# A change to a kernel

A Trainium2 kernel in raw Bass. Each change is traced through the code before it is run; then its result is given, and at the end why.

## The inputs

From the reference program:

~~~python
kernel_name = 'mk_macaron_d1_jaxref_r4_acb5e0'
_drawn_inputs = setup_inputs
def setup_inputs(seed: int=0):
    np.random.seed(seed)
    _w = jnp.asarray
    def _L0_attn_setup():
        import jax, jax.numpy as jnp
        import numpy as np
        B, S, D, H = (2, 512, 256, 16)
        DK = D // H
        NEG = -65504.0
        key = jax.random.key(seed)
        ks = jax.random.split(key, 5)
        scale = 1.0 / np.sqrt(D)
        return {'x': jax.random.normal(ks[0], (B, S, D), dtype=jnp.float32), 'W_q': jax.random.normal(ks[1], (D, D), dtype=jnp.float32) * scale, 'W_k': jax.random.normal(ks[2], (D, D), dtype=jnp.float32) * scale, 'W_v': jax.random.normal(ks[3], (D, D), dtype=jnp.float32) * scale, 'W_o': jax.random.normal(ks[4], (D, D), dtype=jnp.float32) * scale}
    _L0_attn_in = _L0_attn_setup()
    def _L0_ffn_setup():
        import jax, jax.numpy as jnp
        import numpy as np
        B, S, D = (4, 1024, 256)
        H = 1024
        RH = 256
        E = 16
        K = 2
        NS = 1
        def _swiglu(x, w1, w2, w3):
            return jax.nn.silu(x @ w1) * (x @ w2) @ w3
        key = jax.random.key(seed)
        ks = jax.random.split(key, 9)
        s = 0.02
        return {'x': jax.random.normal(ks[0], (B, S, D), dtype=jnp.float32), 'router_w': jax.random.normal(ks[1], (D, E), dtype=jnp.float32) * s, 'expert_bias': jnp.zeros((E,), dtype=jnp.float32), 'shared_w1': jax.random.normal(ks[2], (NS, D, H), dtype=jnp.float32) * s, 'shared_w2': jax.random.normal(ks[3], (NS, D, H), dtype=jnp.float32) * s, 'shared_w3': jax.random.normal(ks[4], (NS, H, D), dtype=jnp.float32) * s, 'routed_w1': jax.random.normal(ks[5], (E, D, RH), dtype=jnp.float32) * s, 'routed_w2': jax.random.normal(ks[6], (E, D, RH), dtype=jnp.float32) * s, 'routed_w3': jax.random.normal(ks[7], (E, RH, D), dtype=jnp.float32) * s}
    _L0_ffn_in = _L0_ffn_setup()
    _d = {'L0_attn_x': _L0_attn_in['x'], 'L0_attn_W_q': _L0_attn_in['W_q'], 'L0_attn_W_k': _L0_attn_in['W_k'], 'L0_attn_W_v': _L0_attn_in['W_v'], 'L0_attn_W_o': _L0_attn_in['W_o'], 'L0_ffn_router_w': _L0_ffn_in['router_w'], 'L0_ffn_expert_bias': _L0_ffn_in['expert_bias'], 'L0_ffn_shared_w1': _L0_ffn_in['shared_w1'], 'L0_ffn_shared_w2': _L0_ffn_in['shared_w2'], 'L0_ffn_shared_w3': _L0_ffn_in['shared_w3'], 'L0_ffn_routed_w1': _L0_ffn_in['routed_w1'], 'L0_ffn_routed_w2': _L0_ffn_in['routed_w2'], 'L0_ffn_routed_w3': _L0_ffn_in['routed_w3']}
    _x0 = _d['L0_attn_x']
    _d['L0_attn_x'] = jax.random.normal(jax.random.fold_in(jax.random.key(seed), 1), (8, 512, 256), dtype=_x0.dtype)
    del _x0
    return _d
def setup_inputs(seed=0):
    import zlib
    import numpy as np
    out = dict(_drawn_inputs(seed))
    spreads = {'L0_ffn_expert_bias': (0.0, 0.54)}
    factors = {'L0_ffn_router_w': 5.86,
     'L0_ffn_routed_w1': 4.339,
     'L0_ffn_routed_w2': 4.295,
     'L0_ffn_routed_w3': 4.292}
    for name, (base, spread) in spreads.items():
        noise = np.random.default_rng([zlib.crc32(name.encode()), seed]).standard_normal(out[name].shape)
        drawn = base * np.exp(spread * noise) if base else spread * noise
        out[name] = jnp.asarray(drawn.astype(out[name].dtype))
    for name, factor in factors.items():
        out[name] = (out[name] * factor).astype(out[name].dtype)
    return out
~~~

## The kernel

This version passes the check below. Parts that the changes do not touch are left out, as marked.

~~~python
import math
from contextlib import ExitStack
import concourse.bass as bass
from concourse import mybir
P = 128
F32 = mybir.dt.float32
F32R = mybir.dt.float32r
BF16 = mybir.dt.bfloat16
I32 = mybir.dt.int32
U32 = mybir.dt.uint32
ALU = mybir.AluOpType
ACT = mybir.ActivationFunctionType
AX = mybir.AxisListType
CT = 4
CHUNK = CT * P
EPS = 1e-5
TOPK = 2
class Shapes:
    def __init__(self, x, router_w, shared_w1, routed_w1):
        self.B, self.S, self.D = x.shape
        self.T = self.B * self.S
        self.NT = self.T // P
        self.NC = self.T // CHUNK
        self.KD = self.D // P
        self.E = router_w.shape[1]
        self.RH = routed_w1.shape[2]
        self.KR = self.RH // P
        self.SH = shared_w1.shape[-1]
        self.JS = self.SH // P
        most = (self.T * TOPK + self.E * (P - 1)) // P
        self.NB = -(-most // 4) * 4
        assert self.S == CHUNK and self.D % P == 0 and self.RH == self.D
class Mem:
    def __init__(self, nc, ctx, tag=""):
        self.nc, self.ctx, self.tag = nc, ctx, tag
    def sb(self, name, shape, dt=F32):
        return self.ctx.enter_context(self.nc.sbuf_tensor(self.tag + name, shape, dt))
    def ps(self, name, shape, dt=F32):
        return self.ctx.enter_context(self.nc.psum_tensor(self.tag + name, shape, dt))
    def sem(self, name):
        return self.nc.alloc_semaphore(self.tag + name)
    def sems(self, name, n):
        return [self.sem(f"{name}{i}") for i in range(n)]
def setup(nc, z, g, dram):
    with ExitStack() as ctx:
# ... lines 46 to 49 left out
        KD, E = z.KD, z.E
        @block.gpsimd
        def _(pool):
            n = [0]
            def done(ins):
                n[0] += 1
                ins.then_inc(made, 1)
                pool.wait_ge(made, n[0])
            done(nc.gpsimd.memset(g.ident[:], 0.0))
            done(nc.gpsimd.affine_select(out=g.ident[:], in_=g.ident[:], compare_op=ALU.not_equal, fill=1.0,
                                         base=0, pattern=[[-1, P]], channel_multiplier=1))
            done(nc.gpsimd.memset(g.before[:], 1.0))
            done(nc.gpsimd.affine_select(out=g.before[:], in_=g.before[:], compare_op=ALU.is_gt, fill=0.0,
                                         base=0, pattern=[[1, P]], channel_multiplier=-1))
            done(nc.gpsimd.memset(g.ones[:], 1.0))
            done(nc.gpsimd.memset(g.zero[:], 0.0))
# ... lines 66 to 74 stand in the diff
        def _(sp):
            n = 0
            def load(dst, src):
                nonlocal n
                sp.dma_start(dst, src).then_inc(loaded, 16)
                n += 16
            load(g.rw[:], dram.router_w.rearrange("(k p) e -> p k e", p=P))
            load(g.bias[:], dram.expert_bias.rearrange("(o e) -> o e", o=1).to_broadcast([P, E]))
            sp.wait_ge(loaded, n)
def norm_first(nc, z, g, dram, x_src):
    with ExitStack() as ctx:
        m = Mem(nc, ctx, "nf_")
        x = m.sb("x", [P, z.NT * z.D])
# ... lines 88 to 95 left out
        x_in = m.sems("x_in", 2)
# ... lines 97 to 105 left out
        xn_out = m.sems("xn_out", 2)
        block = ctx.enter_context(nc.Block())
        @block.sync
        def _(sp):
            def load(c, u):
                sp.dma_start(x[:, bass.ds(c * (CT * z.D), CT * z.D)].rearrange("p (t d) -> p t d", d=z.D),
                             x_src[bass.ds(c * CHUNK, CHUNK), :].rearrange("(t p) d -> p t d", p=P)
                             ).then_inc(x_in[u], 16)
            def store(c, c2, u, more):
                sp.wait_ge(normed, c + 1)
                sp.sem_inc(g.held, 1)
                sp.dma_start(dram.xn[bass.ds(c * CHUNK, CHUNK), :].rearrange("(t p) d -> p t d", p=P), xn[:, u]
                             ).then_inc(xn_out[u], 16)
                if more:
                    sp.wait_ge(x_in[u], c2 * 16 + 32)
                    sp.sem_inc(g.held, 1)
                    load(c + 4, u)
                sp.wait_ge(xnT_in, c + 1)
                sp.sem_inc(g.held, 1)
                sp.dma_start(dram.xnT[:, :, bass.ds(c * CHUNK, CHUNK)], xnT[:, u]).then_inc(xn_out[u], 16)
# ... lines 126 to 130 left out
            with sp.Fori(0, z.NC // 2 - 2) as c2:
                for u in range(2):
                    store(c2 * 2 + u, c2, u, True)
            for c in range(z.NC - 4, z.NC):
                store(c, c // 2, c % 2, False)
            for u in range(2):
                sp.wait_ge(xn_out[u], 32 * (z.NC // 2))
        @block.vector
        def _(dve):
            def tile(c, t):
                return x[:, bass.ds(c * (CT * z.D) + t * z.D, z.D)]
            def moments(c, c2, u):
# ... lines 143 to 146 left out
                dve.sem_inc(g.held, 1)
# ... lines 148 to 150 left out
            def normalize(c, c2, u, first):
# ... lines 152 to 154 left out
                for t in range(CT):
                    ins = nc.vector.tensor_scalar(xn[:, u, t, :], tile(c, t), mv[:, u, t, 0:1],
                                                  rstd[:, u, t:t + 1], ALU.subtract, ALU.mult)
                ins.then_inc(normed, 1)
            def logits(c):
                dve.wait_ge(logit, c + 1)
                nc.vector.tensor_copy(g.logits[:, bass.ds(c * (CT * z.E), CT * z.E)],
                                      psL[:, 0:CT * z.E]).then_inc(logit_in, 1)
# ... lines 163 to 170 left out
            with dve.Fori(1, z.NC // 2 - 1) as c2:
                for u in range(2):
                    chunk(c2 * 2 + u, c2, u, False)
            chunk(z.NC - 2, z.NC // 2 - 1, 0, False)
            normalize(z.NC - 1, z.NC // 2 - 1, 1, False)
            logits(z.NC - 3)
            logits(z.NC - 2)
            logits(z.NC - 1)
        @block.gpsimd
        def _(pool):
            with pool.Fori(0, z.NC // 2) as c2:
                for u in range(2):
                    c = c2 * 2 + u
                    pool.wait_ge(var, c + 1)
                    nc.gpsimd.tensor_tensor(veps[:, u, :], mv[:, u, :, 1], g.eps[:, 0:CT], ALU.add).then_inc(eps_in, 1)
# ... lines 186 to 188 left out
        def _(pe):
# ... lines 190 to 198 left out
            def route(c, u, first):
# ... lines 200 to 202 left out
                for t in range(CT):
                    for k in range(z.KD):
                        ins = pe.matmul(psL[:, t * z.E:(t + 1) * z.E], xnT[:, u, k, t * P:(t + 1) * P],
# ... lines 206 to 210 left out
            with pe.Fori(1, z.NC // 2) as c2:
# ... lines 212 to 214 left out
            route(z.NC - 1, 1, False)
        @block.scalar
        def _(act):
# ... lines 218 to 225 left out
            with act.Fori(1, z.NC // 2) as c2:
                for u in range(2):
                    chunk(c2 * 2 + u, c2, u, False)
def feed_forward(nc, z, g, dram, tag, x_src, fill, out):
    KD, KR, E, NT, RH = z.KD, z.KR, z.E, z.NT, z.RH
    TE = NT * E
    NB, NC = z.NB, z.NC
    BEHIND = NC - 3
    with ExitStack() as ctx:
        m = Mem(nc, ctx, tag)
        ew12 = m.sb("ew12", [P, E, KD, 2 * RH])
        ew3 = m.sb("ew3", [P, E, KR, z.D])
        ewf = ew12[:].rearrange("p e k n -> p (e k n)")
        used = [0]
        def early(shape):
            at, n = used[0], math.prod(shape)
            used[0] += n
            axes = dict(zip("abc", shape))
            names = " ".join(axes)
            return ewf[:, at:at + n].rearrange(f"p ({names}) -> p {names}", **axes)
        raw12 = early([KD, 2, z.SH])
        raw3 = early([z.JS, z.D])
        sw12 = m.sb("sw12", [P, 2, KD, 2, z.SH], F32R)
        sw3 = m.sb("sw3", [P, 2, z.JS, z.D], F32R)
# ... lines 250 to 255 left out
        score, sel, tmp, one1, one2 = (early([NT, E]) for _ in range(5))
        count, upto = early([E, NT]), early([E, NT])
        both = m.sb("both", [P, NT, E], BF16)
        top = m.sb("top", [P, 6, NT])
        small = m.sb("small", [P, 8, E])
        small_i = m.sb("small_i", [P, 2, E], I32)
# ... lines 262 to 269 stand in the diff
        yr = xq[:, 0:2].rearrange("p u t d -> p (u t) d")
        assert used[0] <= E * KD * 2 * RH and KD * CHUNK == 4 * z.D and CHUNK == 2 * RH
        GS = 4
        GW = CT * TOPK * z.D
        yg = ewf[:, 0:GS * GW].rearrange("p (s t k d) -> p s t k d", s=GS, t=CT, k=TOPK)
        acc = ewf[:, GS * GW:GS * GW + 2 * CT * z.D].rearrange("p (u t d) -> p u t d", u=2, t=CT)
        xb0 = GS * GW + 2 * CT * z.D
        xb = ewf[:, xb0:xb0 + (NC - BEHIND) * CT * z.D].rearrange("p (u t d) -> p u t d", u=NC - BEHIND, t=CT)
# ... lines 278 to 280 left out
        psR, psC = bank[6], bank[7]
        rUp, rTx, rTh, rY = bank[0:2], bank[2], bank[3], bank[4:6]
        sw_in = m.sems("sw_in", 6)
# ... lines 284 to 290 left out
        xr_ld = m.sems("xr_ld", 2)
        sh_st = m.sems("sh_st", 2)
# ... lines 293 to 305 left out
        sh_done = m.sem("sh_done")
        xb_ld = m.sems("xb_ld", NC - BEHIND)
        xq_ld = m.sems("xq_ld", 4)
        scat = m.sems("scat", 4)
        all_scat = m.sem("all_scat")
        xs_ld = m.sems("xs_ld", 4)
# ... lines 312 to 314 left out
        rs_done = m.sem("rs_done")
        rh_done = m.sem("rh_done")
        th_done = m.sem("th_done")
        hT_ev = m.sem("hT_ev")
        dn_done = m.sem("dn_done")
# ... lines 320 to 331 stand in the diff
            assert (NB // 4 - 2) % 3 == 0
            with eng.Fori(0, (NB // 4 - 2) // 3) as turn:
                for part in range(3):
                    for r in range(4):
                        body(turn * 3 + (part + 1), r, lambda lag: True)
            for n in range(NB - 4, LAST + 1):
                body(n // 4, n % 4, lambda lag, n=n: 0 <= n - lag < NB)
        def chunks_before(eng, body):
            for c in range(BEHIND):
                body(c, c // 2, c % 2, c == 0, False)
        def chunks_behind(eng, body):
            for c in range(BEHIND, NC):
                body(c, c // 2, c % 2, c == BEHIND, c == NC - 1)
        HALF = z.SH // 2
        cols = [(w, h) for h in range(2) for w in range(2)]
        PIECES = ([(raw12[:, :, w, h * HALF:(h + 1) * HALF], sw12[:, :, :, w, h * HALF:(h + 1) * HALF])
                   for w, h in cols]
                  + [(raw3[:, h * (z.JS // 2):(h + 1) * (z.JS // 2)], sw3[:, :, h * (z.JS // 2):(h + 1) * (z.JS // 2)])
                     for h in range(2)])
        @block.sync
        def _(sp):
            def load_x(c):
                sp.dma_start(rawx[:], dram.xnT[:, :, bass.ds(c * CHUNK, CHUNK)]).then_inc(rawx_ld, 16)
            def load_res(c, u):
                sp.dma_start(xr[:, u], x_src[bass.ds(c * CHUNK, CHUNK), :].rearrange("(t p) d -> p t d", p=P)
                             ).then_inc(xr_ld[u], 16)
            def store(c, u):
                sp.wait_ge(sh_done, c * 4 + 8)
                sp.sem_inc(g.held, 1)
                sp.dma_start(dram.sh[bass.ds(c * CHUNK, CHUNK), :].rearrange("(t p) d -> p t d", p=P), xr[:, u]
                             ).then_inc(sh_st[u], 16)
            load_x(0)
            wsrc = [w.rearrange("(k p) n -> p k n", p=P) for w in (dram.shared_w1, dram.shared_w2, dram.shared_w3)]
            for i, (w, h) in enumerate(cols):
                sp.dma_start(PIECES[i][0], wsrc[w][:, :, h * HALF:(h + 1) * HALF]).then_inc(sw_in[i], 16)
            for h in range(2):
                sp.dma_start(PIECES[4 + h][0], wsrc[2][:, h * (z.JS // 2):(h + 1) * (z.JS // 2), :]
# ... lines 369 to 373 left out
            PER = E // (BEHIND - 1)
            assert PER * (BEHIND - 1) == E
            def load_expert(e):
                for dst, src in ((ew12[:, e, :, 0:RH], dram.routed_w1), (ew12[:, e, :, RH:], dram.routed_w2),
                                 (ew3[:, e], dram.routed_w3)):
                    sp.dma_start(dst, src[e].rearrange("(k p) n -> p k n", p=P)).then_inc(ew_in, 16)
            def fetch(q, r):
# ... lines 381 to 390 stand in the diff
                if c == 2:
# ... lines 392 to 397 stand in the diff
                    sp.wait_ge(sh_st[c % 2], c // 2 * 16)
                    load_res(c, c % 2)
            sp.wait_ge(x_lo, BEHIND + 1)
            sp.wait_ge(all_scat, 1)
            for r in range(4):
                fetch(0, r)
            store(BEHIND - 1, (BEHIND - 1) % 2)
# ... lines 405 to 413 stand in the diff
                sp.dma_start(xb[:, i], x_src[bass.ds((BEHIND + i) * CHUNK, CHUNK), :].rearrange("(t p) d -> p t d", p=P)
                             ).then_inc(xb_ld[i], 16)
            for u in range(2):
                sp.wait_ge(sh_st[u], 16 * ((BEHIND + 1 - u) // 2))
            def load_acc(c, u):
                sp.dma_start(acc[:, u], dram.sh[bass.ds(c * CHUNK, CHUNK), :].rearrange("(t p) d -> p t d", p=P)
                             ).then_inc(acc_ld[u], 16)
# ... lines 421 to 442 stand in the diff
        def _(pool):
            for i, (raw, parts) in enumerate(PIECES[2:]):
                pool.wait_ge(w_hi, i + 3)
                nc.gpsimd.tensor_tensor(parts[:, 1], raw, parts[:, 0], ALU.subtract).then_inc(w_lo, 1)
            HT = CT // 2
            NH = NT // HT
            def load(h):
                pool.dma_start(xq[:, h % 4], dram.xn[bass.ds(h * HT * P, HT * P), :].rearrange("(t p) d -> p t d", p=P)
                               ).then_inc(xq_ld[h % 4], 16)
            def send(h):
                pool.wait_ge(xq_ld[h % 4], 16 * (h // 4 + 1))
                pool.sem_inc(g.held, 1)
                for t in range(HT):
                    for k in range(TOPK):
                        at = TOPK * (h * HT + t) + k
                        nc.gpsimd.indirect_dma_start(
                            dram.xs, bass.IndirectOffsetOnAxis(ap=g.slot[:, at:at + 1], axis=0),
                            xq[:, h % 4, t, :], None).then_inc(scat[h % 4], 16)
            per = 16 * HT * TOPK
            for h in range(4):
                load(h)
            if fill:
                for b0 in range(0, NB, 8):
                    pool.dma_start(dram.xs[b0 * P:(b0 + 8) * P, :].rearrange("(b p) d -> p b d", p=P),
                                   g.zero[:].rearrange("p (o d) -> p o d", o=1).to_broadcast([P, 8, z.D])
                                   ).then_inc(g.filled, 16)
                pool.wait_ge(g.filled, 16 * (NB // 8))
                pool.sem_inc(g.held, 1)
            pool.wait_ge(placed, 1)
            pool.sem_inc(g.held, 1)
            for h in range(NH):
                send(h)
                if h >= 1 and h + 3 < NH:
                    pool.wait_ge(scat[(h - 1) % 4], per * ((h - 1) // 4 + 1))
                    load(h + 3)
# ... lines 478 to 502 stand in the diff
                act.wait_ge(rawx_ld, c * 16 + 16)
                nc.scalar.copy(xparts[:, u, 0], rawx[:]).then_inc(x_hi, 1)
            nc.scalar.activation(score.rearrange("p t e -> p (t e)"), g.logits[:], ACT.Sigmoid).then_inc(scored, 1)
            split_x(0, 0)
            for i, (raw, parts) in enumerate(PIECES):
                act.wait_ge(sw_in[i], 16)
                nc.scalar.copy(parts[:, 0], raw).then_inc(w_hi, 1)
            def chunk(c, c2, u, fresh, last):
                for j in range(z.JS):
                    n = c * z.JS + j
# ... lines 513 to 519 left out
            act.sem_inc(xT_ev, 1)
            def step(q, r, has):
                i = q * 4 + r
                if has(0):
                    act.wait_ge(rup_done, i + 3)
                    nc.scalar.activation(silr[:, r % 2, :], rUp[r % 2][:, 0:RH], ACT.Silu).then_inc(rs_done, 1)
# ... lines 526 to 535 left out
        def _(dve):
            dve.sem_inc(h_done, 2)
            dve.sem_inc(sh_done, 4)
            n = [0]
            def link(ins):
                n[0] += 1
                ins.then_inc(rt, 1)
                dve.wait_ge(rt, n[0])
            v = nc.vector
            over_t = lambda a: a.rearrange("p (o e) -> p o e", o=1).to_broadcast([P, NT, E])
            over_e = lambda a: a.rearrange("p (t o) -> p t o", o=1).to_broadcast([P, NT, E])
# ... lines 547 to 549 left out
            def largest(k):
                link(v.tensor_reduce(top[:, k, :], sel, AX.X, ALU.max))
                link(v.tensor_tensor(tmp, sel, over_e(top[:, k, :]), ALU.is_equal))
            def first_of(k, one):
                link(v.tensor_tensor(tmp, tmp, over_t(g.rev[:]), ALU.mult))
                link(v.tensor_reduce(top[:, 2 + k, :], tmp, AX.X, ALU.max))
                link(v.tensor_tensor(one, over_t(g.rev[:]), over_e(top[:, 2 + k, :]), ALU.is_equal))
            def biased():
                dve.wait_ge(scored, 1)
                link(v.tensor_tensor(sel, score, over_t(g.bias[:]), ALU.add))
                largest(0)
            def without_first():
                link(v.scalar_tensor_tensor(sel, one1, -3.0e38, sel, ALU.mult, ALU.add))
                largest(1)
            def second():
                first_of(1, one2)
                link(v.tensor_tensor(both[:], one1, one2, ALU.add))
                dve.sem_inc(picked, 1)
            def gates(k, one):
                link(v.tensor_tensor(tmp, score, one, ALU.mult))
                link(v.tensor_reduce(top[:, 4 + k, :], tmp, AX.X, ALU.add))
                link(v.tensor_scalar(g.gate[:, :, k], top[:, 4 + k, :], 0.5, None, ALU.mult))
            def tile_counts():
                dve.wait_ge(ranked, 1)
                link(v.tensor_copy(count, psC[:, :].rearrange("p (t e) -> p e t", e=E)))
                link(v.tensor_tensor_scan(upto.rearrange("p e t -> p (e t)"), g.keep[:].rearrange("p e t -> p (e t)"),
                                          count.rearrange("p e t -> p (e t)"), 0.0, ALU.mult, ALU.add))
            def expert_blocks():
                link(v.tensor_scalar(small[:, 0, :], upto[:, :, NT - 1], float(P - 1), None, ALU.add))
                link(v.tensor_copy(small_i[:, 0, :], small[:, 0, :]))
                link(v.tensor_single_scalar(small_i[:, 1, :], small_i[:, 0, :], int(math.log2(P)),
                                            ALU.logical_shift_right))
                link(v.tensor_copy(small[:, 1, :], small_i[:, 1, :]))
                link(v.memset(small[:, 2, :], 1.0))
                link(v.tensor_tensor_scan(small[:, 3, :], small[:, 2, :], small[:, 1, :], 0.0, ALU.mult, ALU.add))
                link(v.tensor_tensor(small[:, 4, :], small[:, 3, :], small[:, 1, :], ALU.subtract))
                link(v.tensor_scalar(small[:, 5, :], small[:, 4, :], float(P), None, ALU.mult))
            def ranks():
                link(v.tensor_tensor(upto, upto, count, ALU.subtract))
                link(v.tensor_tensor(upto, upto, small[:, 5, :].rearrange("p (e o) -> p e o", o=1)
                                     .to_broadcast([P, E, NT]), ALU.add))
                link(v.tensor_tensor(sel, psR[:, :].rearrange("p (t e) -> p t e", e=E),
                                     upto.rearrange("p e t -> p t e"), ALU.add))
            def slots():
                for k, one in enumerate((one1, one2)):
                    link(v.tensor_tensor(tmp, sel, one, ALU.mult))
# ... lines 596 to 604 stand in the diff
                link(v.tensor_copy(bexp_i[:], bexp[:]))
            def residual(c):
                if c < BEHIND:
                    dve.wait_ge(xr_ld[c % 2], c // 2 * 16 + 16)
                    rows = xr[:, c % 2]
                else:
                    dve.wait_ge(xb_ld[c - BEHIND], 16)
                    if c == NC - 1:
                        dve.wait_ge(summed, NC)
                    rows = xb[:, c - BEHIND]
                for t in range(CT):
                    if t % 2 == 0:
                        dve.wait_ge(o_done, c * CT + t + 2)
                    v.scalar_tensor_tensor(rows[:, t, :], psO[t], 0.5, rows[:, t, :],
                                           ALU.mult, ALU.add).then_inc(sh_done, 1)
            def routing(n):
# ... lines 621 to 638 left out
                elif n in (11, 12):
                    gates(n - 11, (one1, one2)[n - 11])
                    if n == 12:
                        dve.sem_inc(weighed, 1)
            def chunk(c, c2, u, fresh, last):
                for j in range(z.JS):
                    n = c * z.JS + j
                    dve.wait_ge(s_done, n + 1)
                    dve.wait_ge(b_done, n + 1)
                    v.tensor_tensor(hid[:, j % 2], sil[:, j % 2, :], psB[j % 2][:, :], ALU.mult).then_inc(h_done, 1)
                    dve.wait_ge(h_hi, n + 1)
                    v.tensor_tensor(hparts[:, j % 2, 1], hid[:, j % 2], hparts[:, j % 2, 0], ALU.subtract
                                    ).then_inc(h_lo, 1)
                    if j == 0 and not fresh:
                        residual(c - 1)
                    if j == 3 and not last:
# ... lines 655 to 660 stand in the diff
            COMBINE_AT = {FIRST_HALF[c] + k: (c, k) for c in range(NC) for k in range(TOPK)}
            def combine(c, k):
                base = acc[:, c % 2] if c < BEHIND else xb[:, c - BEHIND]
                if k == 0:
                    if c < BEHIND:
                        dve.wait_ge(acc_ld[c % 2], c // 2 * 16 + 16)
                    else:
# ... lines 668 to 675 stand in the diff
                    ins = v.scalar_tensor_tensor(base[:, t, :], yg[:, c % GS, t, k, :],
                                                 g.gate[:, c * CT + t:c * CT + t + 1, k], base[:, t, :],
                                                 ALU.mult, ALU.add)
                    if k == 0:
                        ins.then_inc(mid, 1)
                if k == 1:
                    ins.then_inc(summed, 1)
            low_x(0, 0)
            for i, (raw, parts) in enumerate(PIECES[:2]):
                dve.wait_ge(w_hi, i + 1)
                v.tensor_tensor(parts[:, 1], raw, parts[:, 0], ALU.subtract).then_inc(w_lo01, 1)
            chunks_before(dve, chunk)
            residual(BEHIND - 1)
# ... lines 689 to 696 stand in the diff
                    dve.wait_ge(th_done, i)
                    v.tensor_copy(hrT[:, (r - 1) % 2, :], rTh[:, 0:KR * P]).then_inc(hT_ev, 1)
                if has(0):
                    dve.wait_ge(rs_done, i + 1)
                    v.tensor_tensor(hr[:, r % 2, :], silr[:, r % 2, :], rUp[r % 2][:, RH:2 * RH], ALU.mult
                                    ).then_inc(rh_done, 1)
# ... lines 703 to 709 stand in the diff
            residual(NC - 1)
        @block.tensor
        def _(pe):
            pe.sem_inc(tx_done, 4)
            pe.sem_inc(rup_done, 2)
            def rank():
                pe.wait_ge(picked, 1)
# ... lines 717 to 722 stand in the diff
                for w, ps, sem in ((0, psA, a_done), (1, psB, b_done)):
                    if first and j == 0:
                        pe.wait_ge(w_lo01, w + 1)
                    if first and j == z.JS // 2:
                        pe.wait_ge(w_lo, w + 1)
# ... lines 728 to 734 left out
            def down(c, j, first):
                n = c * z.JS + j
                if first and j % (z.JS // 2) == 0:
                    pe.wait_ge(w_lo, 3 + j // (z.JS // 2))
                pe.wait_ge(h_hi, n + 1)
                for t in range(CT):
                    if j == 0 and t % 2 == 0:
                        pe.wait_ge(sh_done, c * CT + t + 2)
# ... lines 743 to 746 left out
                for t in range(CT):
                    ins = pe.matmul(psO[t], hparts[:, j % 2, 1, t * P:(t + 1) * P], sw3[:, 0, j, :],
                                    start=False, stop=(j == z.JS - 1), skip_group_check=True)
                    if j == z.JS - 1:
                        ins.then_inc(o_done, 1)
            def chunk(c, c2, u, fresh, last):
                pe.wait_ge(x_lo, c + 1)
                for j in range(z.JS):
                    up(c, u, j, fresh)
                    if j > 0:
# ... lines 757 to 764 stand in the diff
            pe.wait_ge(ew_in, 3 * 16 * E)
            w12 = ewf
            w3 = ew3[:].rearrange("p e k n -> p (e k n)")
            def turn_x(q, r):
                i = q * 4 + r
# ... lines 770 to 774 left out
            def expert(i):
                return pe.value_load(bexp_i[0:1, bass.ds(i, 1)], min_val=0, max_val=E - 1)
            def step(q, r, has):
                i = q * 4 + r
                if has(0):
# ... lines 780 to 782 left out
                    for k in range(KD):
                        ins = pe.matmul(rUp[r % 2][:, :], xsT[:, r % 2, k * P:(k + 1) * P],
                                        w12[:, bass.ds(e * (KD * 2 * RH) + k * 2 * RH, 2 * RH)],
# ... lines 786 to 799 left out
                if has(2):
                    e = expert(i - 2)
                    pe.wait_ge(hT_ev, i)
                    pe.wait_ge(y_done, i - 1)
                    for k in range(KR):
                        ins = pe.matmul(rY[r % 2][:, 0:z.D], hrT[:, r % 2, k * P:(k + 1) * P],
                                        w3[:, bass.ds(e * (KR * z.D) + k * z.D, z.D)],
# ... lines 807 to 810 left out
            pe.wait_ge(rh_done, NB + 2)
            pe.wait_ge(xT_ev, NB + 1)
            pe.wait_ge(hT_ev, NB + 1)
            pe.wait_ge(y_done, NB + 2)
            chunks_behind(pe, chunk)
            down(NC - 1, z.JS - 1, False)
class Names:
    pass
def residents(nc, z, ctx):
    m = Mem(nc, ctx)
    g = Names()
    g.held = m.sem("held")
    g.filled = m.sem("filled")
    g.zero = m.sb("zero", [P, z.D])
    g.rw = m.sb("rw", [P, z.KD, z.E])
    g.bias = m.sb("bias", [P, z.E])
    g.ident = m.sb("ident", [P, P])
    g.before = m.sb("before", [P, P], BF16)
    g.ones = m.sb("ones", [P, P], BF16)
    g.mhalf = m.sb("mhalf", [P, CT])
# ... lines 831 to 838 stand in the diff
    g.gate = m.sb("gate", [P, z.NT, TOPK])
    return g
def scratch(nc, z):
    d = Names()
    d.xn = nc.dram_tensor("xn_rows", [z.T, z.D], F32).ap()
    d.xnT = nc.dram_tensor("xn_turned", [P, z.KD, z.T], F32).ap()
    d.x1 = nc.dram_tensor("x1_rows", [z.T, z.D], F32).ap()
# ... lines 846 to 852 stand in the diff
    H, DK = 16, 16
    HG = 4
    NG = H // HG
    HD = HG * DK
    MASK = -1.0e30
    NB_ = z.B
    TG = NB_ * NG
    QSCALE = float(DK) ** -0.5
# ... lines 861 to 876 left out
    def value_of(i, s):
        ahead, at, t = {2: (1, 8, 0), 3: (1, 8, 1), 0: (0, 8, 2), 1: (0, 2, 3)}[i % NG]
        c = ours(i // NG + ahead, 0, NB_)
        return (c, t) if s == at and c is not None else None
# ... lines 881 to 898 left out
    with ExitStack() as ctx:
# ... lines 900 to 943 left out
        x1_ld = m.sems("x1_ld", 2)
# ... lines 945 to 951 left out
        aux_full = m.sems("aux_full", RINGX)
        aux_free = m.sems("aux_free", RINGX)
        laid = m.sems("laid", KEEP)
        s1_done = m.sem("s1_done")
        mx_done = m.sem("mx_done")
        max_ld = m.sems("max_ld", 2)
# ... lines 958 to 962 left out
        o_ld = m.sems("o_ld", 2)
# ... lines 964 to 982 left out
        def columns(part, k, i, a):
            lo = HD * i + 32 * a
            return wqk[:, part, k, :, lo:lo + 32].rearrange("p g (d j) -> p g d j", j=2)
        def given(k, i, a):
            return wraw[:, k, i, :].rearrange("p (g j a d) -> p g a d j", g=NG, j=2, a=2)[:, :, a]
        def rows(ap, c):
            return ap[bass.ds(c * CHUNK, CHUNK), :].rearrange("(t p) d -> p t d", p=P)
        @block.sync
        def _(sp):
            def load_x1(c):
                sp.dma_start(x1[:, c % 2], rows(dram.x1, c)).then_inc(x1_ld[c % 2], 16)
            def load_res(c):
                sp.dma_start(xres[:], rows(dram.x1, c)).then_inc(xr_ld, 16)
            def lay_out(G):
# ... lines 997 to 999 left out
                def put(dst, src):
                    sp.dma_start(dst, src).then_inc(laid[s], 16)
                def part(qp, kp, at):
                    for a in range(2):
                        to = 64 * a + DK * at
                        if qp is not None:
                            put(q[to:to + DK, :, :], qp[32 * a:32 * a + 32, :])
                        if kp is not None:
                            put(k[to:to + DK, a:HG:2, :], kp[HD + 32 * a:HD + 32 * a + 32, :])
                if G >= KEEP:
                    sp.wait_ge(s2_done, (G - KEEP + 1) * UN)
                for a in range(2):
                    at = 64 * a + 3 * DK
                    put(q[at:at + 1].rearrange("o p (x n) -> o (p x) n", n=D),
# ... lines 1014 to 1021 left out
            def lay_max(G):
                sp.wait_ge(*gone("max", G))
                for a in range(2):
                    at = 64 * a + 3 * DK
                    sp.dma_start(qT[at:at + 1, G % KEEP, :, :].bitcast(F32),
                                 mT[8 * a:8 * a + 8, G % 2, :].bitcast(F32)).then_inc(max_ld[G % 2], 16)
            def take_out(G):
# ... lines 1029 to 1032 left out
                at = (gr % 2) * HD
                for dst, lo in ((av, 0), (sums, 1)):
                    sp.dma_start(dst[at:at + HD, gr // 2, :], oT[lo:P:2, G % 2, :]).then_inc(o_ld[G % 2], 16)
# ... lines 1036 to 1039 left out
            sp.dma_start(wo[:], dram.W_o.rearrange("(k p) n -> p k n", p=P)).then_inc(wo_in, 16)
            load_res(0)
            sp.wait_ge(cleared, 5)
            for s in range(KEEP):
                for h in range(HG):
                    at = 64 * (h % 2) + 3 * DK
# ... lines 1046 to 1048 left out
            for i in ROUNDS:
                c, gr = i // NG, i % NG
                for s in range(UN):
# ... lines 1052 to 1056 left out
                    if gr == 0 and s == 3 and 0 <= c - 2 < NB_:
                        for k in range(KD):
                            sp.wait_ge(*gone("turn2", (c - 2, k)))
                        sp.dma_start(dram.xnT[:, :, bass.ds((c - 2) * CHUNK, CHUNK)], xnT2[:]).then_inc(xnT2_st, 16)
                    if s == AT_PROJ and proj_of(i, s) is not None:
                        lay_out(i + 2)
                    if gr == 3 and s == 6 and 0 <= c - 1 < NB_:
                        sp.wait_ge(normed2, c)
                        sp.dma_start(rows(dram.xn, c - 1), xn2[:]).then_inc(xn2_st, 16)
                    if s == AT_VALUES + 2 and 0 <= i - 1 < TG:
                        take_out(i - 1)
                    if gr == 2 and s == 10 and 0 <= c - 1 < NB_:
                        for u in range(2):
                            sp.wait_ge(*gone("out", (c - 1, u)))
                        sp.dma_start(rows(dram.x2, c - 1), xres[:]).then_inc(x2_st, 16)
# ... lines 1072 to 1080 left out
        def _(pool):
            p = nc.gpsimd
            def cut(G, n):
# ... lines 1084 to 1087 left out
                pool.sem_inc(g.held, 1)
                own = pT[:, i % SLOTS, 0:heads * w].rearrange("p (h x) -> p h x", h=heads)[:, :, 0:P]
                p.affine_select(out=own, in_=own, compare_op=ALU.is_ge, fill=0.0,
                                base=0, pattern=[[0, heads], [1, P]], channel_multiplier=-1).then_inc(cut_done, 1)
            def deviation(i, c, var, eps, rs):
                pool.wait_ge(var, c + 1)
                p.tensor_tensor(veps[:, i, :], mv[:, i, :, 1], g.eps[:, 0:CT], ALU.add).then_inc(eps, 1)
# ... lines 1095 to 1097 left out
            def done(ins):
                n[0] += 1
                ins.then_inc(made, 1)
                pool.wait_ge(made, n[0])
# ... lines 1102 to 1105 left out
            done(p.affine_select(out=identb[:], in_=identb[:], compare_op=ALU.not_equal, fill=1.0,
                                 base=0, pattern=[[-1, P]], channel_multiplier=1))
            done(p.memset(maskq[:], 0.0))
            done(p.affine_select(out=maskq[:], in_=maskq[:], compare_op=ALU.is_ge, fill=MASK,
                                 base=0, pattern=[[0, HG], [-1, P]], channel_multiplier=1))
            pool.sem_inc(consts, 1)
# ... lines 1112 to 1183 left out
        def _(dve):
            v = nc.vector
            def moments(i, src, count, var):
# ... lines 1187 to 1189 left out
                dve.sem_inc(g.held, 1)
# ... lines 1191 to 1193 left out
            def normalize(i, dst, src, done):
# ... lines 1195 to 1197 left out
                ins.then_inc(done, 1)
# ... lines 1199 to 1223 left out
            def scale(c, k):
# ... lines 1225 to 1228 left out
                v.tensor_tensor(attnT[:, k, :], av[:, k, :], rec[:], ALU.mult).then_inc(scaled, 1)
            def residual(c, u):
# ... lines 1231 to 1235 left out
                v.tensor_tensor(own, own, bank("out", (c, u))[:], ALU.add).then_inc(sem, 1)
# ... lines 1237 to 1296 left out
        def _(pe):
# ... lines 1298 to 1335 left out
            PARTS = ((0, 0), (0, 1), (1, 0))
# ... lines 1337 to 1434 left out
def macaron_kernel(nc, x, W_q, W_k, W_v, W_o, router_w, expert_bias, shared_w1, shared_w2, shared_w3,
# ... lines 1436 to 1438 left out
    dram = scratch(nc, z)
    dram.router_w, dram.expert_bias = router_w, expert_bias
    dram.shared_w1, dram.shared_w2, dram.shared_w3 = shared_w1[0], shared_w2[0], shared_w3[0]
    dram.routed_w1, dram.routed_w2, dram.routed_w3 = routed_w1, routed_w2, routed_w3
    dram.W_q, dram.W_k, dram.W_v, dram.W_o = W_q, W_k, W_v, W_o
# ... lines 1444 to 1472 left out
~~~

## The check

Each version is built for the chip and then run in the instruction-level simulator with its race detector on. The run must end, and the outputs must be finite and agree with the reference within bounds. A version can fail by a data race, a semaphore race, a deadlock, NaN or inf, wrong values, a read of memory that it has not written, or a refusal by the build. The simulator fills memory that was never written with NaN and refuses most reads of bytes that still belong to an earlier tile.

## Change 1, to the kernel above

~~~diff
--- before.py
+++ after.py
@@ -66,9 +66,11 @@
             done(nc.gpsimd.memset(g.mhalf[:], -0.5))
             done(nc.gpsimd.memset(g.eps[:], EPS))
             done(nc.gpsimd.iota(g.rev_i[:], pattern=[[-1, E]], base=E, channel_multiplier=0))
-            done(nc.gpsimd.iota(g.blk_i[:], pattern=[[1, z.NB]], base=0, channel_multiplier=0))
+            done(nc.gpsimd.iota(g.blk_i[:], pattern=[[1, P]], base=0, channel_multiplier=0))
             done(nc.gpsimd.tensor_copy(g.rev[:], g.rev_i[:]))
             done(nc.gpsimd.tensor_copy(g.blk[:], g.blk_i[:]))
+            done(nc.gpsimd.iota(g.row_i[:], pattern=[[0, 1]], base=0, channel_multiplier=1))
+            done(nc.gpsimd.tensor_copy(g.row[:], g.row_i[:]))
             done(nc.gpsimd.memset(g.keep[:], 1.0))
             done(nc.gpsimd.memset(g.keep[:, :, 0:1], 0.0))
         @block.sync
@@ -262,8 +264,24 @@
         bexp = m.sb("bexp", [1, NB])
         bexp_i = m.sb("bexp_i", [1, NB], I32)
         slot_f = m.sb("slot_f", [P, NT, TOPK])
+        home = m.sb("home", [P, NB], U32)
         xq = m.sb("xq", [P, 4, CT // 2, z.D])
         bcmp = early([NB, E])[0:1]
+        QN = 8
+        IN_A, IN_B = QN * P // 2, QN * 3 * NB // 2
+        far0 = E * KD * 2 * RH - 2 * (IN_A + IN_B) - 4 * NT * TOPK - 2 * NB
+        assert used[0] <= far0
+        far_experts = E - -(-(E * KD * 2 * RH - far0) // (KD * 2 * RH))
+        pos_f, blk_f = (ewf[:, far0 + i * NT * TOPK:far0 + (i + 1) * NT * TOPK] for i in range(2))
+        far1 = far0 + 2 * NT * TOPK
+        inA = [ewf[:, far1 + i * IN_A:far1 + (i + 1) * IN_A].bitcast(BF16).rearrange("p (q n) -> p q n", q=QN)
+               for i in range(2)]
+        far2 = far1 + 2 * IN_A
+        inB = [ewf[:, far2 + i * IN_B:far2 + (i + 1) * IN_B].bitcast(BF16)
+               .rearrange("p (q v n) -> p q v n", q=QN, v=3) for i in range(2)]
+        far3 = far2 + 2 * IN_B
+        slot_i = ewf[:, far3:far3 + 2 * NT * TOPK].bitcast(I32).rearrange("p (i n) -> p i n", i=2)
+        home_f = ewf[:, far3 + 2 * NT * TOPK:far3 + 2 * NT * TOPK + 2 * NB].rearrange("p (i n) -> p i n", i=2)
         xs = rawx[:].rearrange("p k (s d) -> p (k s) d", d=z.D)
         silr, hr = sil[:, 0].rearrange("p (s d) -> p s d", s=2), sil[:, 1].rearrange("p (s d) -> p s d", s=2)
         xsT, hrT = hid[:, 0].rearrange("p (s d) -> p s d", s=2), hid[:, 1].rearrange("p (s d) -> p s d", s=2)
@@ -320,12 +338,17 @@
         y_done = m.sem("y_done")
         y_st = m.sems("y_st", 4)
         acc_ld = m.sems("acc_ld", 2)
-        y_ld = m.sems("y_ld", 2 * GS)
+        y_ld = m.sems("y_ld", GS)
+        y_free = m.sem("y_free")
+        inv_made = m.sem("inv_made")
+        inv_done = m.sem("inv_done")
+        homed = m.sem("homed")
         mid = m.sem("mid")
         summed = m.sem("summed")
         out_st = m.sems("out_st", 2)
         block = ctx.enter_context(nc.Block())
         LAST = NB + 1
+        PARTS, INVERT_AT = NT * TOPK // QN, 13
         def steps(eng, body):
             for r in range(4):
                 body(0, r, lambda lag, n=r: 0 <= n - lag < NB)
@@ -381,10 +404,6 @@
                 sp.wait_ge(tx_done, q * 4 + r + 1)
                 sp.sem_inc(g.held, 1)
                 sp.dma_start(xs[:, r], dram.xs[bass.ds(q * (4 * P) + r * P, P), :]).then_inc(xs_ld[r], 16)
-            def put(q, r):
-                sp.wait_ge(y_done, q * 4 + r + 3)
-                sp.sem_inc(g.held, 1)
-                sp.dma_start(dram.ys[bass.ds(q * (4 * P) + r * P, P), :], yr[:, r]).then_inc(y_st[r], 16)
             for c in range(2, BEHIND + 1):
                 sp.wait_ge(x_lo, c)
                 load_x(c)
@@ -392,6 +411,8 @@
                     sp.wait_ge(weighed, 1)
                     sp.wait_ge(w_lo, 4)
                 for e in range((c - 2) * PER, (c - 1) * PER):
+                    if e == far_experts:
+                        sp.wait_ge(homed, 1)
                     load_expert(e)
                 store(c - 2, c % 2)
                 if c < BEHIND:
@@ -405,9 +426,6 @@
             with sp.Fori(0, NB // 4 - 1) as q:
                 for r in range(4):
                     fetch(q + 1, r)
-                    put(q, r)
-            for r in range(4):
-                put(NB // 4 - 1, r)
             sp.wait_ge(tx_done, NB + 4)
             load_x(BEHIND + 1)
             for i in range(NC - BEHIND):
@@ -421,22 +439,31 @@
             def store_out(c, u, src):
                 sp.dma_start(out[bass.ds(c * CHUNK, CHUNK), :].rearrange("(t p) d -> p t d", p=P), src
                              ).then_inc(out_st[u], 16)
+            def load_y(c):
+                sp.dma_start(yg[:, c % GS], dram.yk[bass.ds(c * (CT * TOPK * P), CT * TOPK * P), :]
+                             .rearrange("(t k p) d -> p t k d", k=TOPK, p=P)).then_inc(y_ld[c % GS], 16)
             load_acc(0, 0)
+            for r in range(4):
+                sp.wait_ge(y_st[r], 16 * (NB // 4))
+            load_y(0)
             load_acc(1, 1)
+            load_y(1)
+            load_y(2)
             sp.wait_ge(x_lo, BEHIND + 2)
             load_x(BEHIND + 2)
-            for c in range(BEHIND):
+            load_y(3)
+            for c in range(NC):
                 sp.wait_ge(summed, c + 1)
-                store_out(c, c % 2, acc[:, c % 2])
-                if c + 2 < BEHIND:
-                    sp.wait_ge(out_st[c % 2], c // 2 * 16 + 16)
-                    load_acc(c + 2, c % 2)
-            for c in range(BEHIND, NC):
-                sp.wait_ge(summed, c + 1)
-                sp.wait_ge(sh_done, c * CT + CT + 4)
-                store_out(c, c % 2, xb[:, c - BEHIND])
-            for r in range(4):
-                sp.wait_ge(y_st[r], 16 * (NB // 4 + 1))
+                if c < BEHIND:
+                    store_out(c, c % 2, acc[:, c % 2])
+                    if c + 2 < BEHIND:
+                        sp.wait_ge(out_st[c % 2], c // 2 * 16 + 16)
+                        load_acc(c + 2, c % 2)
+                else:
+                    sp.wait_ge(sh_done, c * CT + CT + 4)
+                    store_out(c, c % 2, xb[:, c - BEHIND])
+                if c + GS < NC:
+                    load_y(c + GS)
             for u in range(2):
                 sp.wait_ge(out_st[u], 16 * (NC // 2))
         @block.gpsimd
@@ -478,25 +505,16 @@
             for s in range(4):
                 pool.wait_ge(scat[s], per * (NH // 4))
             pool.sem_inc(all_scat, 1)
-            def gather(c):
-                if c >= GS:
-                    pool.wait_ge(summed, c - (GS - 1))
-                    pool.sem_inc(g.held, 1)
-                for t in range(CT):
-                    if t % HT == 0 and c > 0:
-                        pool.wait_ge(y_ld[2 * ((c - 1) % GS) + t // HT], per * ((c - 1) // GS + 1))
-                        pool.sem_inc(g.held, 1)
-                    for k in range(TOPK):
-                        at = TOPK * (c * CT + t) + k
-                        nc.gpsimd.indirect_dma_start(
-                            yg[:, c % GS, t, k, :], None, dram.ys,
-                            bass.IndirectOffsetOnAxis(ap=g.slot[:, at:at + 1], axis=0)
-                        ).then_inc(y_ld[2 * (c % GS) + t // HT], 16)
-            for r in range(4):
-                pool.wait_ge(y_st[r], 16 * (NB // 4 + 1))
+            pool.wait_ge(homed, 1)
+            for i in range(NB):
+                pool.wait_ge(y_done, i + 3)
                 pool.sem_inc(g.held, 1)
-            for c in range(NC):
-                gather(c)
+                if i >= 2:
+                    pool.wait_ge(y_st[(i - 2) % 4], 16 * ((i - 2) // 4 + 1))
+                    pool.sem_inc(y_free, 1)
+                nc.gpsimd.indirect_dma_start(
+                    dram.yk, bass.IndirectOffsetOnAxis(ap=home[:, i:i + 1], axis=0), yr[:, i % 4, :], None
+                ).then_inc(y_st[i % 4], 16)
         @block.scalar
         def _(act):
             def split_x(c, u):
@@ -596,9 +614,38 @@
                     link(v.tensor_reduce(slot_f[:, :, k], tmp, AX.X, ALU.add))
                 link(v.tensor_copy(g.slot[:], slot_f[:].rearrange("p t k -> p (t k)")))
                 dve.sem_inc(placed, 1)
+            def places():
+                link(v.tensor_copy(slot_i[:, 0, :], slot_f[:].rearrange("p t k -> p (t k)")))
+                link(v.tensor_single_scalar(slot_i[:, 1, :], slot_i[:, 0, :], int(math.log2(P)),
+                                            ALU.logical_shift_right))
+                link(v.tensor_copy(blk_f, slot_i[:, 1, :]))
+                link(v.scalar_tensor_tensor(pos_f, blk_f, -float(P), slot_f[:].rearrange("p t k -> p (t k)"),
+                                            ALU.mult, ALU.add))
+            def marks(i):
+                q = slice(i * QN, i * QN + QN)
+                if i >= 2:
+                    dve.wait_ge(inv_done, i - 1)
+                A, B = inA[i % 2], inB[i % 2]
+                wide = lambda a, n: a.rearrange("p (q o) -> p q o", o=1).to_broadcast([P, QN, n])
+                flat = lambda a, n: a.rearrange("p (o n) -> p o n", o=1).to_broadcast([P, QN, n])
+                v.tensor_tensor(A, wide(pos_f[:, q], P), flat(g.blk[:], P), ALU.is_equal).then_inc(inv_made, 1)
+                link(v.tensor_tensor(B[:, :, 0, :], wide(blk_f[:, q], NB), flat(g.blk[:, 0:NB], NB), ALU.is_equal))
+                v.tensor_tensor(B[:, :, 1, :], B[:, :, 0, :], wide(g.blk[:, q], NB), ALU.mult).then_inc(inv_made, 1)
+                v.tensor_scalar(B[:, :, 2, :], B[:, :, 0, :], g.row[:, 0:1], None, ALU.mult).then_inc(inv_made, 1)
+            def homes():
+                dve.wait_ge(inv_done, NT * TOPK // QN)
+                taken, part, row = (psR[:, i * NB:(i + 1) * NB] for i in range(3))
+                link(v.tensor_scalar(home_f[:, 1, :], taken, -1.0, 1.0, ALU.mult, ALU.add))
+                link(v.tensor_scalar(home_f[:, 0, :], g.blk[:, 0:NB], float(P), g.row[:, 0:1], ALU.mult, ALU.add))
+                link(v.scalar_tensor_tensor(home_f[:, 0, :], home_f[:, 0, :], float(NT * TOPK * P), home_f[:, 1, :],
+                                            ALU.add, ALU.mult))
+                link(v.scalar_tensor_tensor(home_f[:, 1, :], part, float(P), home_f[:, 0, :], ALU.mult, ALU.add))
+                link(v.tensor_tensor(home_f[:, 0, :], row, home_f[:, 1, :], ALU.add))
+                link(v.tensor_copy(home[:], home_f[:, 0, :]))
+                dve.sem_inc(homed, 1)
             def block_experts():
                 link(v.tensor_tensor(bcmp, small[0:1, 3, :].rearrange("p (o e) -> p o e", o=1).to_broadcast([1, NB, E]),
-                                     g.blk[0:1, :].rearrange("p (b o) -> p b o", o=1).to_broadcast([1, NB, E]),
+                                     g.blk[0:1, 0:NB].rearrange("p (b o) -> p b o", o=1).to_broadcast([1, NB, E]),
                                      ALU.is_le))
                 link(v.tensor_reduce(bexp[:], bcmp, AX.X, ALU.add))
                 link(v.tensor_scalar(bexp[:], bexp[:], float(E - 1), None, ALU.min))
@@ -655,6 +702,12 @@
                         low_x(1 - u, c + 1)
                     if c < 2:
                         routing(n)
+                    if n >= INVERT_AT and (n - INVERT_AT) % 2 == 0 and (n - INVERT_AT) // 2 < PARTS:
+                        if n == INVERT_AT:
+                            places()
+                        marks((n - INVERT_AT) // 2)
+                    if n == INVERT_AT + 2 * PARTS + 2:
+                        homes()
                     if (n - BEHIND * z.JS) in COMBINE_AT:
                         combine(*COMBINE_AT[n - BEHIND * z.JS])
             FIRST_HALF = [3, 6, 8, 11, 14, 16, 19, 22]
@@ -668,8 +721,7 @@
                         dve.wait_ge(xb_ld[c - BEHIND], 16)
                         if c < NC - 1:
                             dve.wait_ge(sh_done, c * CT + CT + 4)
-                    for b in range(2):
-                        dve.wait_ge(y_ld[2 * (c % GS) + b], 16 * (CT // 2) * TOPK * (c // GS + 1))
+                    dve.wait_ge(y_ld[c % GS], 16 * (c // GS + 1))
                 else:
                     dve.wait_ge(mid, c * CT + CT)
                 for t in range(CT):
@@ -689,8 +741,7 @@
             dve.sem_inc(rh_done, 2)
             dve.sem_inc(hT_ev, 1)
             dve.sem_inc(y_done, 2)
-            for r in range(4):
-                dve.sem_inc(y_st[r], 16)
+            dve.sem_inc(y_free, 4)
             def step(q, r, has):
                 i = q * 4 + r
                 if has(1):
@@ -703,7 +754,7 @@
                 if has(2):
                     s = (r - 2) % 4
                     dve.wait_ge(dn_done, i - 1)
-                    dve.wait_ge(y_st[s], (q * 16 if r < 2 else q * 16 + 16))
+                    dve.wait_ge(y_free, i - 1)
                     v.tensor_copy(yr[:, s, :], rY[r % 2][:, 0:z.D]).then_inc(y_done, 1)
             steps(dve, step)
             chunks_behind(dve, chunk)
@@ -717,6 +768,13 @@
                 marks = both[:].rearrange("p t e -> p (t e)")
                 pe.matmul(psR[:, 0:TE], g.before[:, :], marks, start=True, stop=True)
                 pe.matmul(psC[:, 0:TE], g.ones[:, :], marks, start=True, stop=True).then_inc(ranked, 1)
+            def invert(i):
+                pe.wait_ge(inv_made, 3 * i + 3)
+                for q in range(QN):
+                    ins = pe.matmul(psR[:, 0:3 * NB], inA[i % 2][:, q, :],
+                                    inB[i % 2][:, q, :, :].rearrange("p v n -> p (v n)"),
+                                    start=(i == 0 and q == 0), stop=(i == PARTS - 1 and q == QN - 1))
+                ins.then_inc(inv_done, 1)
             def up(c, u, j, first):
                 n = c * z.JS + j
                 pe.wait_ge(h_done, n + 1)
@@ -757,8 +815,11 @@
                         down(c, j - 1, fresh)
                     elif not fresh:
                         down(c - 1, z.JS - 1, False)
-                    if isinstance(c, int) and c == 0 and j == 4:
+                    if c == 0 and j == 4:
                         rank()
+                    at = c * z.JS + j - INVERT_AT - 2
+                    if at >= 0 and at % 2 == 0 and at // 2 < PARTS:
+                        invert(at // 2)
             chunks_before(pe, chunk)
             down(BEHIND - 1, z.JS - 1, False)
             pe.wait_ge(sh_done, BEHIND * CT + 4)
@@ -831,8 +892,10 @@
     g.eps = m.sb("eps", [P, CT])
     g.rev_i = m.sb("rev_i", [P, z.E], I32)
     g.rev = m.sb("rev", [P, z.E])
-    g.blk_i = m.sb("blk_i", [P, z.NB], I32)
-    g.blk = m.sb("blk", [P, z.NB])
+    g.blk_i = m.sb("blk_i", [P, P], I32)
+    g.blk = m.sb("blk", [P, P])
+    g.row_i = m.sb("row_i", [P, 1], I32)
+    g.row = m.sb("row", [P, 1])
     g.keep = m.sb("keep", [P, z.E, z.NT])
     g.logits = m.sb("logits", [P, z.NT * z.E])
     g.slot = m.sb("slot", [P, z.NT * TOPK], U32)
@@ -846,7 +909,7 @@
     d.x2 = nc.dram_tensor("x2_rows", [z.T, z.D], F32).ap()
     d.sh = nc.dram_tensor("x_plus_shared", [z.T, z.D], F32).ap()
     d.xs = nc.dram_tensor("rows_by_slot", [z.NB * P, z.D], F32).ap()
-    d.ys = nc.dram_tensor("outputs_by_slot", [z.NB * P, z.D], F32).ap()
+    d.yk = nc.dram_tensor("outputs_by_choice", [(z.NT * TOPK + z.NB) * P, z.D], F32).ap()
     return d
 def attention(nc, z, g, dram):
     KD, E, D = z.KD, z.E, z.D
~~~

### Trace

1. Hunks in order.
 - Setup: `g.blk_i` iota becomes P wide; new `g.row_i`, `g.row`.
 - Allocation: `home` U32; views `pos_f`, `blk_f`, `inA`, `inB`, `slot_i`, `home_f` at the top of `ewf`.
 - Semaphores: `y_ld` goes from 8 to 4; `y_free`, `inv_made`, `inv_done`, `homed` are new (net zero).
 - Sync: `put` is removed; a `homed` wait precedes expert 12; `load_y` and the output loop are reworked.
 - Pool: gathers are replaced by 80 scatters of `yr` into `dram.yk`.
 - DVE: `places`, `marks`, `homes`; combine waits on one `y_ld`; `y_free` replaces the `y_st` wait.
 - PE: `invert` into `psR`.
 - Residents and DRAM: wider `blk`, `yk` replaces `ys`.

2. Sizes. T=4096, NT=32, NC=8, E=16, JS=8, BEHIND=5. `most` = (8192+2032)//128 = 79, so NB=80. IN_A=512, IN_B=960. far0 = 16384-2944-256-160 = 13024. far1=13152, far2=14176, far3=16096; `slot_i` ends at 16224 and `home_f` at 16384, exactly the end. Printed early allocations sum to 4096+2048+2560+1024+1280 = 11008; lines 250 to 255 are not shown, and `assert used[0] <= far0` guards them. far_experts = 16-ceil(3360/1024) = 12, whose weights start at 12288. Experts 0 to 11 end below 13024, so only 12 to 15 touch the new views.

3. Setup values. Iota over 128 columns fills `g.blk` wholly; `g.row` is the partition number. Each goes through `done`, which waits. Both are written before any read. SBUF grows by under 1 KiB; the total cannot be formed from the printed lines.

4. Inversion schedule. DVE `marks(i)` runs at n=13+2i (13 to 27), PE `invert(i)` at n=15+2i (15 to 29), `homes` at n=31, all inside the 40 positions of `chunks_before`. For i=0 PE waits `inv_made` 3, from A, B1 and B2; B0 is ordered by `link`. For i=2 DVE waits `inv_done` 1, given by `invert(0)` at PE n=15, while DVE is at n=17. For i=7 it waits 6, from `invert(5)` at n=25, with DVE at 27. `homes` waits 8, from n=29. PE is never behind a later DVE action, so there is no cycle. Reuse of `inA[i % 2]` is covered.

5. Does PSUM hold the sum? `psR` is bank 6. `rank()` used it at n=4 and `ranks()` reads it in routing; the routing dispatch is partly unseen, but `slot_f`, which `places` needs, derives from it. The first `invert` waits on DVE marks that come after routing. `start` is true only for i=0, q=0, so the bank's bits are cleared once and 64 matmuls of 240 columns add. The accumulating group shares its bank with nothing printed: `rUp`, `rTx`, `rTh`, `rY` are banks 0 to 5. Line 278 to 280 hides where psA, psB and psO lie.

6. Values. A marks slot mod 128, B0 the block, B1 the choice number 0 to 63, B2 the partition 0 to 127; bf16 holds all exactly. Column q of `slot_f` is 2t+k. For a taken slot, home = (2t+k)*128+p. `load_y` reads row c*1024+(t*2+k)*128+p, the same row. For an empty slot home = 8192+b*128+p, at most 18431, and `yk` has 144*128=18432 rows. All destinations are unique, as the Trainium skill's DMA page requires of a scatter. The fp32 arithmetic is exact.

7. Operand legality. The instructions of `homes` take one PSUM tensor each; `psR` is read by DVE only. Inputs start at partition 0. Mixed immediate and [P,1] scalar in one `tensor_scalar` is not forbidden by the vector page. `.bitcast(BF16)` on a contiguous fp32 slice doubles the elements: 512 to 1024 = 8*128, 960 to 1920 = 8*3*80. The builder's view of it is not shown; nothing printed contradicts it.

8. `homed`. Sync waits for it at c=5, e=12. DVE reaches n=31 in chunk 3, needing `residual(2)` and thus `load_res(2)`, issued at c=2. Chunk 3 needs only x loads issued earlier. The wait is met, and it orders all reads of the far views before the experts 12 to 15 arrive.

9. The `yr` ring. Block j's copy raises `y_done` to j+3, and Pool waits i+3. DVE before block j waits `y_free` j+1: 4 given at the start plus j-3 from Pool. Increment number j-3 comes at Pool i=j-2 after `y_st` of block j-4. So for j=4 it is scatter 0, for j=40 scatter 36, for j=79 scatter 75. The slot is free, and Pool needs only block j-2 for it, so no deadlock. Per semaphore one scatter is in flight: before i, scatters up to i-2 are waited for. Pool's increments follow `y_done` 5, hence follow DVE's own 4; no ambiguous meeting. Each `y_st[r]` ends at 16*20=320, which sync waits for.

10. Which waits left with `put`? It waited `y_done` up to 82, so all expert matmuls were finished before `load_x(BEHIND + 1)` and the `xb` loads. Now only `sp.wait_ge(tx_done, NB + 4)` stands before them. `rawx`, alias `xs`, is read by the turns, which `tx_done` covers. But `xb` lies in ewf 10240 to 13312, experts 10 to 12, and `load_acc(0, 0)` in 8192 to 9216, expert 8. Up-matmuls of block 79 (order in lines 786 to 799 unseen) may still read `w12`. Which bytes? `bexp` is the number of ends at or before b, capped at 15. At most 79 blocks are used, so block 79 is always expert 15, at 15360 and up. Blocks 77 and 78 also belong to the last experts or surplus. The bytes are disjoint.

11. Would a detector count the dynamic read as all of `ewf`? In `norm_first`, `load(c + 4, u)` writes `x` at a register offset while DVE reads `tile(c+1, t)` at another, with no order between them, and this version passes. Actual addresses appear to be compared. Residual doubt remains. `ew3` is a separate tensor and is not overwritten.

12. `load_y(0)` writes experts 0 and 1 after all `y_st`, hence after the last down-matmul. Output loop: c=0 waits `summed` 1, stores, waits `out_st[0]` 16, loads acc 2, then y 4 into slot 0. c=3 loads y 7 into slot 3. c=7 waits `sh_done` 36, met by `residual(7)`. `load_y(3)` waits behind `x_lo` 7, given at position 3 of chunk 5; combine(3,0) is at 11. `out_st` ends at 64 each. `y_ld[c % 4]` reaches 16 then 32, matching combine.

13. Weighing. Order, addresses and counts close. The riskiest new access is the early `xb` load next to expert reads of `ewf`, closed by step 10's count: at most 79 blocks are used, which keeps block 79's reads at 15360 and above. A conservative race detector or a refused bitcast remain smaller possibilities. The forecast is a pass.

Verdict before the run: it passes the check (chance of passing: 77 in 100).

### Result

The version passed the check. It also gave the right result on a Trainium2 chip.

## Why change 1 passed

A near version failed with a data race:

~~~text
RaceCondition: Single-core race (core 0)
WRITE(outputs_by_choice) without proper synchronization with prior op WRITE(outputs_by_choice) that updates f1_y_st2 to 224, but this WRITE only waited on f1_y_st2 >= 208. Both are SDMA packets (numbered per (queue, engine) ring, over the whole run, in the order their producers registered them): prior is packet #144 on SWDGE queue 0 (qPoolDynamic) engine 0; current is packet #145 on SWDGE queue 0 (qPoolDynamic) engine 0: same ring (engine 0), but no packet from #144 up to (not including) #145 carries DMB or WB, and a bit on the later packet itself orders nothing before it. Remedy: DMB or WB on [cut]
[cut]
~~~

From that version to this one:

~~~diff
--- before.py
+++ after.py
@@ -637,7 +637,7 @@
                 taken, part, row = (psR[:, i * NB:(i + 1) * NB] for i in range(3))
                 link(v.tensor_scalar(home_f[:, 1, :], taken, -1.0, 1.0, ALU.mult, ALU.add))
-                link(v.tensor_scalar(home_f[:, 0, :], home_f[:, 1, :], float(NT * TOPK * P), g.row[:, 0:1],
-                                     ALU.mult, ALU.add))
-                link(v.tensor_tensor(home_f[:, 0, :], home_f[:, 0, :], home_f[:, 1, :], ALU.mult))
+                link(v.tensor_scalar(home_f[:, 0, :], g.blk[:, 0:NB], float(P), g.row[:, 0:1], ALU.mult, ALU.add))
+                link(v.scalar_tensor_tensor(home_f[:, 0, :], home_f[:, 0, :], float(NT * TOPK * P), home_f[:, 1, :],
+                                            ALU.add, ALU.mult))
                 link(v.scalar_tensor_tensor(home_f[:, 1, :], part, float(P), home_f[:, 0, :], ALU.mult, ALU.add))
                 link(v.tensor_tensor(home_f[:, 0, :], row, home_f[:, 1, :], ALU.add))
@@ -910,5 +910,5 @@
     d.sh = nc.dram_tensor("x_plus_shared", [z.T, z.D], F32).ap()
     d.xs = nc.dram_tensor("rows_by_slot", [z.NB * P, z.D], F32).ap()
-    d.yk = nc.dram_tensor("outputs_by_choice", [(z.NT * TOPK + 1) * P, z.D], F32).ap()
+    d.yk = nc.dram_tensor("outputs_by_choice", [(z.NT * TOPK + z.NB) * P, z.D], F32).ap()
     return d
 def attention(nc, z, g, dram):
~~~

Of the scatter semaphores, Pool scatter `i` into `dram.yk` waits only for `y_st[(i - 2) % 4]`, and its `y_done` wait orders no scatter, so scatters `i - 1` and `i` may be in flight together. Their rows must therefore differ.

A taken slot goes to its own row below 8192. For an empty slot, the first `home_f[:, 0, :]` line gives `128*b + p`. The next adds 8192 and multiplies by 1, so the row is `8192 + 128*b + p`. The largest is 18431, and `(z.NT * TOPK + z.NB) * P` is 18432.

The near version dropped `b`: every empty slot on partition `p` went to row `8192 + p`, in a `yk` with a single spare block. The message fits consecutive scatters. `f1_y_st2` reaches 224 with block 54. Block 55 has waited on that semaphore only for block 50, which is 208. The pair is likely blocks 54 and 55, both with an empty slot on the same partition.

The deciding rule is in the DMA skill page and the message alike: one queue or ring does not order two DMAs' writes; the completion semaphore does. `load_y` never reads rows from 8192 on, so the near fault would likely not alter the output on a chip (not run). This version passed the simulator and, separately, gave the right result on the chip.

The trace in hindsight. The forecast was right. Step 6 decided it: "All destinations are unique", with 18431 inside 18432 rows. Step 9's "scatters up to i-2 are waited for" shows why that uniqueness must hold across scatters, though the trace cites the page only for repeats inside one scatter and does not join the two. No conclusion is false. Step 7's "take one PSUM tensor each" is inexact: three of the six instructions of `homes` read `psR` and three read no PSUM, so it should say at most one.

Step 10's "Blocks 77 and 78 also belong to the last experts or surplus" rests on the drawn routing and on the unseen matmul order. Step 11's view of the detector is a guess. Step 5 leaves the psA, psB and psO banks unseen. The pass settles the bitcast doubt of step 7, and that no race is reported for the early `xb` load on these inputs.

To carry over. When several indirect scatters may be in flight together, check that padding or empty entries have distinct destination rows across those scatters, not only within one, and that the destination tensor has room for all of them.
